# A change to a kernel

A Trainium2 kernel in raw Bass. Each change is traced through the code before it is run; then its result is given, and at the end why.

## The kernel

This version passes the check below. Parts that the changes do not touch are left out, as marked.

~~~python
from contextlib import ExitStack
import concourse.bass as bass
from concourse import mybir
F32 = mybir.dt.float32
BF16 = mybir.dt.bfloat16
I32 = mybir.dt.int32
U32 = mybir.dt.uint32
F32R = mybir.dt.float32r
ALU = mybir.AluOpType
ACT = mybir.ActivationFunctionType
AX = mybir.AxisListType
P = 128
# ... lines 13 to 24 left out
    def sb(self, name, shape, dt=F32):
        return self.stack.enter_context(self.nc.sbuf_tensor(f"{self.name}_{name}", shape, dt))
    def ps(self, name, shape, dt=F32):
        return self.stack.enter_context(self.nc.psum_tensor(f"{self.name}_{name}", shape, dt))
    def sem(self, name):
        self.used.append(self.nc.alloc_semaphore(f"{self.name}_{name}"))
        return self.used[-1]
    def sems(self, name, n):
        return [self.sem(f"{name}{i}") for i in range(n)]
    def block(self):
        return self.stack.enter_context(self.nc.Block())
class Chain:
    def __init__(self, eng, sem, per_tile=0):
        self.eng, self.sem, self.per_tile, self.base, self.n = eng, sem, per_tile, 0, 0
    def at(self, t):
        self.base, self.n = t * self.per_tile, 0
    def __call__(self, ins):
        self.go(ins)
        self.wait(self.n)
    def go(self, ins):
        self.n += 1
        ins.then_inc(self.sem, 1)
    def wait(self, n):
        self.eng.wait_ge(self.sem, self.base + n)
    def end(self):
        assert self.n == self.per_tile, (self.n, self.per_tile)
def tiles(eng, n, stages, ring=2):
    most = max(lag for lag, _ in stages)
    start = -(-(most + ring) // ring) * ring
    stop = start + max(0, (n - 1 - start) // ring) * ring
    def step(s, r):
        for lag, f in stages:
            if not isinstance(s, int) or 0 <= s - lag < n:
                f(s - lag, (r - lag) % ring)
    for s in range(start):
        step(s, s)
    if stop > start:
        with eng.Fori(start // ring, stop // ring) as i:
            for r in range(ring):
                step(i * ring + r, r)
    for s in range(max(start, stop), n + most):
        step(s, s)
def at_least(eng, sem, t, back, scale=1):
    if not isinstance(t, int) or t - back >= 0:
        eng.wait_ge(sem, (t - back + 1) * scale)
def landed(eng, sems, t, j, ring, back=0):
    if not isinstance(t, int) or t - back * ring >= 0:
        eng.wait_ge(sems[j], (t - j + (1 - back) * ring) * (16 // ring))
def landed_n(eng, sems, t, j, ring, n, back=0):
    if not isinstance(t, int) or t - back * ring >= 0:
        eng.wait_ge(sems[j], (t - j + (1 - back) * ring) * (16 * n // ring))
def pair_landed(eng, sems, t, j, n, back=0):
# ... lines 77 to 79 left out
def layer_norm(v, chain, x, st, mv, rows, waited):
    chain(v.bn_stats(st[0:rows, :], x))
    v.sem_inc(waited, 1)
    chain(v.bn_aggr(mv[0:rows, 0:2], st[0:rows, :]))
    chain(v.tensor_scalar(mv[0:rows, 2:3], mv[0:rows, 1:2], EPS, None, ALU.add))
# ... lines 85 to 87 left out
    g.ident = top.sb("ident", [P, P])
    g.ones = top.sb("ones", [P, P])
    g.onesb = top.sb("onesb", [P, P], BF16)
    g.before = top.sb("before", [P, P])
    g.upto = top.sb("upto", [P, P], BF16)
    g.after = top.sb("after", [P, P])
    g.count = top.sb("count", [P, P])
    g.pidx = top.sb("pidx", [P, 1])
    g.minus_half = top.sb("minus_half", [P, 64])
# ... lines 97 to 119 left out
def index_tables(nc, g, place, recD, recS, edge0, src, dst, attr):
    ET, EP, NH, PAD, ZERO, N = g.ET, g.EP, g.NH, g.PAD, g.ZERO, g.N
    E = src.shape[0]
    FULL = E // ET
# ... lines 124 to 141 left out
        pick = ph.sb("pick", [NH, 2, 2, P])
# ... lines 143 to 145 left out
        earlier = ph.sb("earlier", [P, ET, 2])
        place_f = ph.sb("place_f", [P, 2, ET])
        deg = ph.sb("deg", [P, 2, ET])
        norm = ph.sb("norm", [P, 2, ET])
        psH = ph.ps("psH", [P, 2, 512])
        psL = ph.ps("psL", [P, 4, 512])
        psN = ph.ps("psN", [P, 512])
        keyed, padded, loaded, hot, summed, counted, totals, firsts, based, turned = (
            ph.sem(n) for n in ("keyed", "padded", "loaded", "hot", "summed", "counted", "totals", "firsts", "based", "turned"))
        picked, looked, look_step, degrees, norms, setup = (
            ph.sem(n) for n in ("picked", "looked", "look_step", "degrees", "norms", "setup"))
# ... lines 157 to 249 left out
            def take(t, j):
                at_least(v, looked, t, 0)
                chain.at(t)
                at_least(v, look_step, t, 1, 5)
                chain.go(v.tensor_tensor(prod[:, 0:3, :], psL[:, j, 0:3 * P].rearrange("p (c l) -> p c l", l=P),
                                         is_lo[:, 0, t, :].unsqueeze(1).to_broadcast([P, 3, P]), ALU.mult))
                chain.go(v.tensor_tensor(prod[:, 3:5, :], psL[:, 2 + j, 0:2 * P].rearrange("p (c l) -> p c l", l=P),
                                         is_lo[:, 1, t, :].unsqueeze(1).to_broadcast([P, 2, P]), ALU.mult))
                for n in range(2):
                    chain.go(v.scalar_tensor_tensor(same[:, n, :],
                                                    row[:, n, :].rearrange("p (q t) -> p t q", t=ET)[:, t, :],
                                                    keyf[:, n, bass.ds(t, 1)], g.after[:, :], ALU.is_equal, ALU.mult,
                                                    accum_out=earlier[:, t, n:n + 1]))
                chain.wait(2)
                chain.go(v.tensor_reduce(look[:, t, :], prod[:, :, :], AX.X, ALU.add))
                chain.end()
# ... lines 266 to 287 left out
def gcn_tables(nc, g, top):
    ET, EP = g.ET, g.EP
# ... lines 290 to 300 left out
        parts = ph.sb("parts", [1, 2, EP], F32R)
        turned = ph.sb("turned", [ET, 2, P])
        psT = ph.ps("psT", [P, 512])
        loaded, transposed, copied, stored, rows, step_done, one, scanned, high, split, placed = (
            ph.sem(n) for n in ("loaded", "transposed", "copied", "stored", "rows", "step", "one", "scanned", "high",
                                "split", "placed"))
# ... lines 307 to 360 left out
    D, NT, ET, R = g.D, g.NT, g.ET, 8
    assert NT in (2 * ET - 1, 2 * ET)
    with Phase(nc, "stats") as ph:
        xt = ph.sb("xt", [P, R, D])
        xn = ph.sb("xn", [P, R, D])
        xsq = ph.sb("xsq", [P, R, D])
        st = ph.sb("st", [P, R, 6])
        mv = ph.sb("mv", [P, R, 3])
        rstd = ph.sb("rstd", [P, R])
# ... lines 370 to 374 left out
        loaded, stored = ph.sems("loaded", R), ph.sems("stored", R // 2)
        cleared, stat_step, rooted, normed, squared, summed, all_summed, headed, staged, waited = (
            ph.sem(n) for n in ("cleared", "stat_step", "rooted", "normed", "squared", "summed", "all_summed", "headed",
                                "staged", "waited"))
# ... lines 379 to 401 left out
            def norm(t, j):
                r = node_rows(g, t)
                at_least(v, rooted, t, 0)
                at_least(v, summed, t, R)
                v.tensor_scalar(xn[0:r, j, :], xt[0:r, j, :], mv[0:r, j, 0:1], rstd[0:r, j:j + 1],
                                ALU.subtract, ALU.mult).then_inc(normed, 1)
# ... lines 408 to 457 left out
    D, ET, N, R = g.D, g.ET, g.N, 4
    C = D // P
    with Phase(nc, f"gcn{layer}") as ph:
        wt = ph.sb("wt", [P, C, D])
# ... lines 462 to 468 left out
        bias = ph.sb("bias", [P, D])
# ... lines 470 to 476 left out
        idx = ph.sb("idx", [P, R, 1], I32)
        xt = ph.sb("xt", [P, R, D])
        xn = ph.sb("xn", [P, R, D]) if first else xt
        st = ph.sb("st", [P, R, 6])
        mv = ph.sb("mv", [P, R, 3])
        rstd = ph.sb("rstd", [P, R])
# ... lines 483 to 490 left out
        psS = ph.ps("psS", [P, 512])
# ... lines 492 to 494 left out
        landed_x, stored = ph.sems("gathered", R), ph.sems("stored", R)
        weights, summed, moments, rooted_c, scaled, projected_c, ready, prep, vrow = (
            ph.sem(n) for n in ("weights", "summed", "moments", "rooted_c", "scaled", "projected_c", "ready", "prep", "vrow"))
        staged, stat_step, rooted, normed, aggregated, carried, wstaged, projected, rectified, differed, squared, \
            added = (ph.sem(n) for n in ("staged", "stat_step", "rooted", "normed", "aggregated", "carried", "wstaged",
                                              "projected", "rectified", "differed", "squared", "added"))
        high, low, vparts, w_high = ph.sem("high"), ph.sem("low"), ph.sem("vparts"), ph.sem("w_high")
        zeroed, zero_stored, waited = ph.sem("zeroed"), ph.sem("zero_stored"), ph.sem("waited")
# ... lines 503 to 660 left out
            def norm(s, j):
                at_least(v, rooted, s, 0)
                at_least(v, aggregated, s, R)
                v.tensor_scalar(xn[:, j, :], xt[:, j, :], mv[:, j, 0:1], rstd[:, j:j + 1],
                                ALU.subtract, ALU.mult).then_inc(normed, 1)
# ... lines 666 to 686 left out
def route(nc, g, x, W_router, b_router, probs):
    D, NT, N, R = g.D, g.NT, g.N, 4
    C = D // P
    X = W_router.shape[1]
    TT = probs.shape[1]
# ... lines 692 to 694 left out
        idx = ph.sb("idx", [P, R, 1], I32)
        xt = ph.sb("xt", [P, R, D])
        gt = ph.sb("gt", [P, R, D])
        xn = ph.sb("xn", [P, R, D])
        xT = ph.sb("xT", [P, R, D])
        st = ph.sb("st", [P, R, 6])
        mv = ph.sb("mv", [P, R, 3])
        rstd = ph.sb("rstd", [P, R])
        most = ph.sb("most", [P, TT])
        whole = ph.sb("whole", [P, TT])
        psT = ph.ps("psT", [P, 2, 512])
        psR = ph.ps("psR", [P, 2, 512])
        loaded, gathered, stored, nstored = (ph.sems(n, R) for n in ("loaded", "gathered", "stored", "nstored"))
        weights, staged, mixed, stat_step, rooted, normed, turned, copied, routed, taken, waited = (
            ph.sem(n) for n in ("weights", "staged", "mixed", "stat_step", "rooted", "normed", "turned", "copied",
                                "routed", "taken", "waited"))
# ... lines 711 to 766 left out
            def copy(t, j):
                r = node_rows(g, t)
                at_least(act, normed, t, 0)
                act.dma_start(g.xn[bass.ds(t * P, r), :], xn[0:r, j, :]).then_inc(nstored[j], 16)
                at_least(act, turned, t, 0)
                at_least(act, routed, t, R)
                act.copy(xT[:, j, :], psT[:, j % 2, :]).then_inc(copied, 1)
# ... lines 774 to 781 left out
            def mix(t, j):
                landed(v, loaded, t, j, R)
                landed(v, gathered, t, j, R)
                at_least(v, rooted, t, R)
                v.tensor_tensor(xt[:, j, :], xt[:, j, :], gt[:, j, :], ALU.add).then_inc(mixed, 1)
                at_least(v, mixed, t, 0)
                chain.at(t)
                layer_norm(v, chain, xt[:, j, :], st[:, j, :], mv[:, j, :], P, waited)
                chain.end()
            def norm(t, j):
                at_least(v, rooted, t, 0)
                at_least(v, turned, t, R)
                landed(v, nstored, t, j, R, 1)
                v.tensor_scalar(xn[:, j, :], xt[:, j, :], mv[:, j, 0:1], rstd[:, j:j + 1],
                                ALU.subtract, ALU.mult).then_inc(normed, 1)
            def take(t, j):
                at_least(v, routed, t, 0)
                if isinstance(t, int) and t == 0:
                    v.wait_ge(weights, 32)
                v.tensor_tensor(probs[:, t, :], psR[:, j % 2, 0:X], br[:, :], ALU.add).then_inc(taken, 1)
# ... lines 802 to 813 left out
def choose(nc, g, probs, K, upto_tile, in_tile):
    TT, X = probs.shape[1], probs.shape[2]
    Q = P // X
    J = TT // Q
# ... lines 818 to 820 left out
    with Phase(nc, "choose") as ph:
        turned = ph.sb("turned", [P, J, P])
        count = ph.sb("count", [P, 1])
# ... lines 824 to 830 left out
        both = ph.sb("both", [P, 2])
# ... lines 832 to 835 left out
        rank = ph.sb("rank", [P, TT, X])
# ... lines 837 to 843 left out
        summed, summed_sb, prefixed, marked, marks_pe, marks_sb, stored, final = (
# ... lines 845 to 965 left out
def slot_rows(nc, g, K, upto_tile, in_tile, tile_of, rest, row):
    X, TT = upto_tile.shape[1], upto_tile.shape[2]
    Q = tile_of.shape[1]
    S = K // Q
    with Phase(nc, "slots") as ph:
# ... lines 971 to 975 left out
        begun, found_step = ph.sem("begun"), ph.sem("found_step")
        block = ph.block()
        @block.gpsimd
        def _(pool):
            begin = Chain(pool, begun)
# ... lines 981 to 995 left out
def experts(nc, g, K, tile_of, rest, row, W_up, b_up, W_down, b_down):
    D, R, Q, X = g.D, 4, tile_of.shape[1], tile_of.shape[2]
    C = D // P
    GR = X // W_up.shape[0]
    F = W_up.shape[2]
    S = K // Q
    M = -(-F // P)
    FULL = F // P
# ... lines 1004 to 1014 left out
    with Phase(nc, "experts") as ph:
# ... lines 1016 to 1034 left out
        hid = ph.sb("hid", [P, 4, K])
        hid_hi = ph.sb("hid_hi", [P, M, K], F32R)
        hid_lo = ph.sb("hid_lo", [P, M, K], F32R)
        psT = ph.ps("psT", [P, 2, 512])
        psU = ph.ps("psU", [P, U, 512])
        psO = ph.ps("psO", [P, Q, 512])
# ... lines 1041 to 1043 left out
        staged, located, turned, x_high, x_low, up_high, up_low, dn_high, dn_low, upped, activated = (
            ph.sem(n) for n in ("staged", "located", "turned", "x_high", "x_low", "up_high", "up_low", "dn_high",
                                "dn_low", "upped", "activated"))
        hid_low, downed, out_step, waited = (ph.sem(n) for n in ("hid_low", "downed", "out_step", "waited"))
        block = ph.block()
        @block.sync
        def _(sp):
# ... lines 1051 to 1056 left out
            def load(e, j):
# ... lines 1058 to 1064 left out
                for k in range(B):
# ... lines 1066 to 1068 left out
                    whole = [m for m in batch[k] if m < FULL]
# ... lines 1070 to 1109 left out
        def _(pe):
            def turn(e, j, q):
# ... lines 1112 to 1153 left out
        def _(act):
# ... lines 1155 to 1172 left out
            def activate(e, j):
                for m in range(M):
# ... lines 1175 to 1180 left out
                    act.activation(hid_hi[0:width[m], m, :], psU[0:width[m], m % U, 0:K], ACT.Silu,
                                   bias=bup[0:width[m], bass.ds(e // GR, 1), m])
                    act.activation(hid[0:width[m], n, :], psU[0:width[m], m % U, 0:K], ACT.Silu,
                                   bias=bup[0:width[m], bass.ds(e // GR, 1), m]).then_inc(activated, 1)
# ... lines 1185 to 1241 left out
def attention_scores(nc, g, H, Wqkv, bqkv, score, value):
    D, ET = g.D, g.ET
    C, R, DK = D // P, 2, g.D // H
    with Phase(nc, "score") as ph:
# ... lines 1246 to 1249 left out
        bias = ph.sb("bias", [P, 3, D])
        idx = ph.sb("idx", [P, R, 2], I32)
        xt = ph.sb("xt", [P, R, 2, D])
        xn = ph.sb("xn", [P, R, 2, D])
        x_hi = ph.sb("x_hi", [P, R, 2, D], F32R)
        x_lo = ph.sb("x_lo", [P, R, 2, D], F32R)
        st = ph.sb("st", [P, R, 2, 6])
        mv = ph.sb("mv", [P, R, 2, 2])
        ve = ph.sb("ve", [P, R, 2])
        rstd = ph.sb("rstd", [P, R, 2])
# ... lines 1260 to 1262 left out
        psT = ph.ps("psT", [P, 2, 512])
        psP = ph.ps("psP", [P, 6, 512])
        gathered = ph.sems("gathered", R)
        weights, staged, stat_step, rooted, normed, turned, high, low, projected, score_step, waited = (
            ph.sem(n) for n in ("weights", "staged", "stat_step", "rooted", "normed", "turned", "high", "low",
                                "projected", "score_step", "waited"))
# ... lines 1269 to 1282 left out
        def _(pool):
            pool.wait_ge(edges, 16)
            def gather(t, j):
# ... lines 1286 to 1294 left out
            def root(t, j):
# ... lines 1296 to 1300 left out
        def _(pe):
# ... lines 1302 to 1304 left out
            def turn(t, j):
# ... lines 1306 to 1326 left out
        def _(act):
# ... lines 1328 to 1330 left out
            for n in range(3):
                act.copy(w_hi[:, n, :, :], raw[:, n * C:(n + 1) * C, :]).then_inc(w_high, 1)
            def heighten(t, j):
                at_least(act, projected, t, 2, 3)
                at_least(act, turned, t, 0, 2)
                act.copy(x_hi[:, j, :, :], psT[:, :, :]).then_inc(high, 1)
            tiles(act, ET, [(0, heighten)], R)
        @block.vector
        def _(v):
            v.wait_ge(weights, 96)
            v.wait_ge(edges, 16)
            for n in range(3):
                v.wait_ge(w_high, n + 1)
                ins = v.tensor_tensor(w_lo[:, n, :, :], raw[:, n * C:(n + 1) * C, :], w_hi[:, n, :, :], ALU.subtract)
# ... lines 1345 to 1347 left out
            def stats(t, j):
# ... lines 1349 to 1353 left out
                for n in range(2):
                    v.sem_inc(waited, 1)
# ... lines 1356 to 1358 left out
            def norm(t, j):
                at_least(v, rooted, t, 0)
                at_least(v, turned, t, R, 2)
                for n in range(2):
                    ins = v.tensor_scalar(xn[:, j, n, :], xt[:, j, n, :], mv[:, j, n, 0:1], rstd[:, j, n:n + 1],
                                          ALU.subtract, ALU.mult)
                ins.then_inc(normed, 1)
            def lower(t, j):
                at_least(v, high, t, 0)
                v.tensor_tensor(x_lo[:, j, :, :], psT[:, :, :], x_hi[:, j, :, :], ALU.subtract).then_inc(low, 1)
            def take(t, j):
                scores.at(t)
                if isinstance(t, int) and t == 0:
                    v.wait_ge(w_low, 1)
                v.wait_ge(projected, 3 * t + 1)
                scores(v.tensor_tensor(q[:, :], psP[:, j * 3, :], bias[:, 0, :], ALU.add))
                v.wait_ge(projected, 3 * t + 2)
                scores(v.tensor_tensor(k[:, :], psP[:, j * 3 + 1, :], bias[:, 1, :], ALU.add))
                scores(v.tensor_tensor(q[:, :], q[:, :], k[:, :], ALU.mult))
                scores(v.tensor_reduce(dots[:, :], q[:, :].rearrange("p (h d) -> p h d", h=H), AX.X, ALU.add))
                scores(v.tensor_scalar(dots[:, :], dots[:, :], float(DK) ** -0.5, None, ALU.mult))
                scores(v.tensor_tensor(score[:, t, :], dots[:, :], g.edgeS[:, t, 4:12], ALU.add))
                v.wait_ge(projected, 3 * t + 3)
                scores(v.tensor_tensor(value[:, t, :], psP[:, j * 3 + 2, :], bias[:, 2, :], ALU.add))
                scores.end()
            tiles(v, ET, [(4, take), (2, lower), (1, norm), (0, stats)], R)
def attention_weights(nc, g, H, score):
    ET, EP = g.ET, g.EP
    G = 4
    BIG = 1e30
    with Phase(nc, "weigh") as ph:
# ... lines 1390 to 1395 left out
        psT = ph.ps("psT", [P, 2, 512])
        psB = ph.ps("psB", [P, 2, 512])
        inverse = ph.sb("inverse", [P, ET * H])
        turned, copied, shifted, raised, step_done, totalled, back, keys = (
            ph.sem(n) for n in ("turned", "copied", "shifted", "raised", "step", "totalled", "back", "keys"))
# ... lines 1401 to 1403 left out
        def _(sp):
            sp.dma_start(key[:, :], g.rowsS.partition_broadcast(H)).then_inc(keys, 16)
        @block.tensor
        def _(pe):
            for k in range(ET // G):
                if k >= 2:
                    pe.wait_ge(copied, k - 1)
                for m in range(G):
                    mm = pe.transpose(psT[0:H, k % 2, m * P:(m + 1) * P], score[:, k * G + m, :], g.ident[:, :])
                mm.then_inc(turned, 1)
# ... lines 1414 to 1419 left out
        def _(act):
            for k in range(ET // G):
                act.wait_ge(turned, k + 1)
                act.copy(a[:, k * 512:(k + 1) * 512], psT[0:H, k % 2, :]).then_inc(copied, 1)
# ... lines 1424 to 1426 left out
        def _(v):
# ... lines 1428 to 1431 left out
            step(v.tensor_tensor(goes_on[:, 1:EP], key[:, 1:EP], key[:, 0:EP - 1], ALU.is_equal))
            step(v.tensor_scalar(bar[:, 0:EP], goes_on[:, :], -1.0, BIG, ALU.add, ALU.mult))
            before, behind = bar[:, 0:EP], bar[:, 1:EP + 1]
            v.wait_ge(copied, ET // G)
            step(v.tensor_tensor_scan(b[:, :], before, a[:, :], -BIG, ALU.add, ALU.max))
            step(v.tensor_tensor_scan(c[:, ::-1], behind[:, ::-1], b[:, ::-1], -BIG, ALU.add, ALU.max))
            step(v.tensor_tensor(a[:, :], a[:, :], c[:, :], ALU.subtract))
            v.sem_inc(shifted, 1)
# ... lines 1440 to 1442 left out
            v.sem_inc(totalled, 1)
# ... lines 1444 to 1446 left out
def attention_rows(nc, g, H, Wo, bo, weight, value):
    D, ET, R = g.D, g.ET, 4
    C = D // P
    with Phase(nc, "mixv") as ph:
        wt = ph.sb("wt", [P, C, D])
# ... lines 1452 to 1456 left out
        bias = ph.sb("bias", [P, D])
# ... lines 1458 to 1465 left out
        stored = ph.sems("stored", R)
        weights, zeroed, zero_stored, weighted, aggregated, carried, projected, biased = (
            ph.sem(n) for n in ("weights", "zeroed", "zero_stored", "weighted", "aggregated", "carried", "projected",
                                "biased"))
        keys, linked, high, low, w_high, w_low = (
            ph.sem(n) for n in ("keys", "linked", "high", "low", "w_high", "w_low"))
# ... lines 1472 to 1475 left out
        def _(sp):
            sp.dma_start(wt[:, :, :], Wo.rearrange("(c p) n -> p c n", p=P)).then_inc(weights, 16)
            sp.dma_start(bias[:, :], bo.partition_broadcast(P)).then_inc(weights, 16)
            sp.dma_start(key[:, 0:ET, :].rearrange("p t l -> p (t l)"), g.rowsS.partition_broadcast(P)).then_inc(keys, 16)
            sp.wait_ge(weights, 32)
            sp.dma_start(g.attn[g.ZERO:g.ZERO + 1, :], bias[0:1, :]).then_inc(zero_stored, 16)
            def store(s, j):
                at_least(sp, biased, s, 0)
                sp.dma_start(g.attn[bass.ds(tile(s) * P, P), :], row[:, j, :]).then_inc(stored[j], 16)
            tiles(sp, ET, [(0, store)], R)
            for j in range(R):
                sp.wait_ge(stored[j], 16 * (ET // R))
# ... lines 1488 to 1492 left out
        def _(pe):
# ... lines 1494 to 1500 left out
            def project(s, j):
                if isinstance(s, int) and s == 0:
# ... lines 1503 to 1512 left out
        def _(act):
            act.wait_ge(weights, 32)
            act.copy(w_hi[:, :, :], wt[:, :, :]).then_inc(w_high, 1)
            def heighten(s, j):
                at_least(act, carried, s, 0, C)
                at_least(act, projected, s, R)
                act.copy(agg_hi[:, j, :, :], agg[:, j, :, :]).then_inc(high, 1)
            tiles(act, ET, [(0, heighten)], R)
        @block.vector
        def _(v):
# ... lines 1523 to 1525 left out
            v.wait_ge(weights, 32)
            v.wait_ge(w_high, 1)
            v.tensor_tensor(w_lo[:, :, :], wt[:, :, :], w_hi[:, :, :], ALU.subtract).then_inc(w_low, 1)
            v.wait_ge(keys, 16)
            def weigh(s, j):
                at_least(v, aggregated, s, R)
                v.tensor_scalar(same[:, j, :], key[:, tile(s), :], g.edgeS[:, tile(s), 0:1], None, ALU.is_equal)
                v.tensor_tensor(wv[:, j, :].rearrange("p (h d) -> p h d", h=H),
                                value[:, tile(s), :].rearrange("p (h d) -> p h d", h=H),
                                weight[:, tile(s), :].unsqueeze(2).to_broadcast([P, H, D // H]), ALU.mult)\
                    .then_inc(weighted, 1)
            def compare(s, j):
                at_least(v, carried, s, R, C)
                v.tensor_scalar(link[:, j, :], key[:, tile(s), :], key[:, tile(s) + 1, 0:1], None, ALU.is_equal)\
                    .then_inc(linked, 1)
            def carry(s, j):
                at_least(v, aggregated, s, 0)
                at_least(v, carried, s, 1, C)
                at_least(v, linked, s, 0)
                at_least(v, low, s, R)
                for h in range(C):
                    of = zero[:, 0:1] if isinstance(s, int) and s == 0 else agg[:, (j - 1) % R, h, 0:1]
                    v.scalar_tensor_tensor(agg[:, j, h, :], link[:, j, :], of, psA[:, j, h * P:(h + 1) * P],
                                           ALU.mult, ALU.add).then_inc(carried, 1)
            def lower(s, j):
                at_least(v, high, s, 0)
                v.tensor_tensor(agg_lo[:, j, :, :], agg[:, j, :, :], agg_hi[:, j, :, :], ALU.subtract).then_inc(low, 1)
            def add_bias(s, j):
                at_least(v, projected, s, 0)
                landed(v, stored, s, j, R, 1)
# ... lines 1556 to 1567 stand in the diff
        w2t = ph.sb("w2t", [P, HC, D])
# ... lines 1569 to 1623 stand in the diff
                sp.dma_start(xt[0:r, j, :], g.x[bass.ds(t * P, r), :]).then_inc(loaded[j], 16)
# ... lines 1625 to 1656 stand in the diff
            def turn(t, j):
# ... lines 1658 to 1779 stand in the diff
    E = src.shape[0]
    g.EP = -(-E // P) * P
    g.ET = g.EP // P
    g.NT = -(-g.N // P)
    g.NH = g.NT + 1
    g.PAD = g.NH * P - 1
    g.ZERO = g.EP
    def scratch(name, shape):
        return nc.dram_tensor(name, shape, F32, kind="Internal").ap()
    g.recD = scratch("recD", [g.EP + 1, 4])
    g.recS = scratch("recS", [g.EP + 1, 12])
    g.rowsD = scratch("rowsD", [2, g.EP])
    g.rowsS = scratch("rowsS", [g.EP])
    g.attn = scratch("attn", [g.EP + 1, g.D])
    g.conv = [scratch(f"conv{n}", [g.EP + 1, g.D]) for n in range(3)]
    g.x = scratch("x1", [g.N, g.D])
    g.xn = scratch("xn", [g.N, g.D])
    g.marks = scratch("marks", [-(-g.NT // 16) * 16 * 32, 2, P])
    with Phase(nc, "all") as top:
        constants(nc, g, top)
        g.node_row = top.sb("node_row", [P, 2, g.NH], I32)
        with Phase(nc, "gnn0") as mid:
            total = mid.sb("total", [P, g.D])
            square = mid.sb("square", [P, g.D])
            with Phase(nc, "records") as sub:
                place = sub.sb("place", [P, 2, g.ET], I32)
# ... lines 1806 to 1815 left out
        X = w["L0_ffn_W_router"].shape[1]
        Q = P // X
        TT = -(-g.NT // (4 * Q)) * 4 * Q
        K = g.N // X
        with Phase(nc, "ffn0") as mid:
            parts = -(-K // P)
            tile_of, rest, row = (mid.sb(n, [P, parts, X]) for n in ("tile_of", "rest", "row"))
# ... lines 1823 to 1838 left out
        cap = -(-g.N * 5 // 16)
        cap = max(1, min(-(-cap // 128) * 128, g.N))
        top_two(nc, g, out, w["L1_ffn_router_w"], w["L1_ffn_w1"], w["L1_ffn_b1"], w["L1_ffn_w2"], w["L1_ffn_b2"], cap)
# ... lines 1842 to 1859 left out
~~~

## The check

Each version is built for the chip and then run in the instruction-level simulator with its race detector on. The run must end, and the outputs must be finite and agree with the reference within bounds. A version can fail by a data race, a semaphore race, a deadlock, NaN or inf, wrong values, a read of memory that it has not written, or a refusal by the build. The simulator fills memory that was never written with NaN and refuses most reads of bytes that still belong to an earlier tile. The race detector takes semaphore waits and drains, with what follows from them, as order. Queue order serves between TensorE's matmuls and transposes, except in the row-tile case below; on another engine it does not order a compute instruction's write after an earlier compute instruction's read, whatever the distance. It also counts as data races, when nothing orders them, two engines on one PSUM bank and 32-partition quadrant, reads included; two matmuls from different row tiles of one tiling mode into one bank and quadrant; and two Pool instructions in which different Q7 cores both read or both write the same 16 partitions, the cores being counted from each operand's start partition. A wait on an engine's compute instruction covers its earlier compute instructions. Most reads of SBUF or PSUM bytes last written under another tensor's name are refused, padding included.

## Change 1, to the kernel above

~~~diff
--- before.py
+++ after.py
@@ -1556,12 +1556,13 @@
                 v.tensor_tensor(row[:, j, :], psZ[:, j % 2, :], bias[:, :], ALU.add).then_inc(biased, 1)
             tiles(v, ET, [(5, lower), (6, add_bias), (3, carry), (1, compare), (0, weigh)], R)
 def top_two(nc, g, out, router_w, w1, b1, w2, b2, cap):
-    D, NT, N, R = g.D, g.NT, g.N, 8
+    D, NT, N, R, S = g.D, g.NT, g.N, 16, 4
     C = D // P
     X, F = w1.shape[0], w1.shape[2]
     HID = X * F
     A = HID + X
     HC = HID // P
+    K3 = 3 * X
     assert HC * P == HID and X == 8
     with Phase(nc, "two") as ph:
         wt = ph.sb("wt", [P, C, A])
@@ -1569,55 +1570,63 @@
         w2_hi = ph.sb("w2_hi", [P, HC, D], F32R)
         w2_lo = ph.sb("w2_lo", [P, HC, D], F32R)
         b2t = ph.sb("b2t", [X, D])
-        b1t = ph.sb("b1t", [P, HID])
-        idx = ph.sb("idx", [P, R, 1], I32)
+        b2_hi = ph.sb("b2_hi", [X, D], F32R)
+        b2_lo = ph.sb("b2_lo", [X, D], F32R)
+        b2x = ph.sb("b2x", [K3, D], F32R)
+        b1row = ph.sb("b1row", [1, HID])
+        b1rest = ph.sb("b1rest", [1, HID])
+        b1parts = ph.sb("b1parts", [1, 3, A], BF16)
+        b1x = ph.sb("b1x", [3, A], BF16)
+        afterb = ph.sb("afterb", [P, P], BF16)
+        idx = ph.sb("idx", [P, S, 1], I32)
         xt = ph.sb("xt", [P, R, D])
         gt = ph.sb("gt", [P, R, D])
-        xn = ph.sb("xn", [P, R, D])
-        xT = ph.sb("xT", [P, R, D])
-        st = ph.sb("st", [P, R, 6])
-        mv = ph.sb("mv", [P, R, 3])
-        rstd = ph.sb("rstd", [P, R])
-        pre = ph.sb("pre", [P, R, HID])
-        hid = ph.sb("hid", [P, R, HID])
-        scaled = ph.sb("scaled", [P, R, A])
-        h_hi = ph.sb("h_hi", [P, R, HC, P], F32R)
-        h_lo = ph.sb("h_lo", [P, R, HC, P], F32R)
-        weightT = ph.sb("weightT", [X, R, P])
-        top8 = ph.sb("top8", [P, R, 8])
-        at8 = ph.sb("at8", [P, R, 8], U32)
-        gap = ph.sb("gap", [P, R, 1])
-        th = ph.sb("th", [P, R, 1])
-        picked = ph.sb("picked", [P, R, 2, X])
-        more = ph.sb("more", [P, R, X])
-        chosen = ph.sb("chosen", [P, R, X], BF16)
-        before = ph.sb("before", [P, R, X], BF16)
-        share = ph.sb("share", [P, R, X])
-        res = ph.sb("res", [P, R, D])
+        xn = ph.sb("xn", [P, S, D])
+        xT = ph.sb("xT", [P, S, D])
+        st = ph.sb("st", [P, S, 6])
+        mv = ph.sb("mv", [P, S, 3])
+        rstd = ph.sb("rstd", [P, S])
+        shift = ph.sb("shift", [P, S])
+        hid = ph.sb("hid", [P, S, HID])
+        scaled = ph.sb("scaled", [P, S, HID + K3])
+        h_hi = ph.sb("h_hi", [P, S, HC, P], F32R)
+        h_lo = ph.sb("h_lo", [P, S, HC, P], F32R)
+        weightT = ph.sb("weightT", [K3, S, P], F32R)
+        top8 = ph.sb("top8", [P, S, 8])
+        at8 = ph.sb("at8", [P, S, 8], U32)
+        gap = ph.sb("gap", [P, S, 1])
+        th = ph.sb("th", [P, S, 1])
+        picked = ph.sb("picked", [P, S, 2, X])
+        more = ph.sb("more", [P, S, X])
+        chosen = ph.sb("chosen", [P, S, X], BF16)
+        share = ph.sb("share", [P, S, X])
+        weight = ph.sb("weight", [P, S, X])
+        res = ph.sb("res", [P, S, D])
         psT = ph.ps("psT", [P, 2, 512])
         psH = ph.ps("psH", [P, 2, 512])
         psR = ph.ps("psR", [P, 512])
         psS = ph.ps("psS", [P, 512])
         psO = ph.ps("psO", [P, 2, 512])
-        loaded, gathered, stored = (ph.sems(n, R) for n in ("loaded", "gathered", "stored"))
+        loaded, gathered = (ph.sems(n, R) for n in ("loaded", "gathered"))
+        stored = ph.sems("stored", S)
         weights, staged, mixed, stat_step, rooted, normed, turned, copied, hidden, pick_step, bent, curved, ranked = (
             ph.sem(n) for n in ("weights", "staged", "mixed", "stat_step", "rooted", "normed", "turned", "copied",
                                 "hidden", "pick_step", "bent", "curved", "ranked"))
-        scale_step, scaled_turned, scaled_low, scaled_copied, combined, taken, finished, waited, begun, halved = (
-            ph.sem(n) for n in ("scale_step", "scaled_turned", "scaled_low", "scaled_copied", "combined", "taken", "finished",
-                                "waited", "begun", "halved"))
+        scale_step, scaled_turned, scaled_low, scaled_copied, combined, finished, waited, begun, parts, placed, halved, weight_low, prepared = (
+            ph.sem(n) for n in ("scale_step", "scaled_turned", "scaled_low", "scaled_copied", "combined", "finished",
+                                "waited", "begun", "parts", "placed", "halved", "weight_low", "prepared"))
         block = ph.block()
-        PICK, SCALE = 8, 3
+        PICK, SCALE = 6, 5
         @block.sync
         def _(sp):
+            sp.dma_start(b1row[:, :], b1.rearrange("e f -> (e f)").rearrange("(o n) -> o n", o=1)).then_inc(weights, 16)
+            sp.dma_start(b2t[:, :], b2).then_inc(weights, 16)
+            sp.dma_start(w2t[:, :, :], w2.rearrange("e f h -> (e f) h").rearrange("(k p) h -> p k h", p=P))\
+                .then_inc(weights, 16)
             for c in range(C):
                 sp.dma_start(wt[:, c, 0:HID].rearrange("p (e f) -> p e f", f=F),
                              w1[:, c * P:(c + 1) * P, :].rearrange("e p f -> p e f")).then_inc(weights, 16)
             sp.dma_start(wt[:, :, HID:A], router_w.rearrange("(c p) e -> p c e", p=P)).then_inc(weights, 16)
-            sp.dma_start(w2t[:, :, :], w2.rearrange("e f h -> (e f) h").rearrange("(k p) h -> p k h", p=P))\
-                .then_inc(weights, 16)
-            sp.dma_start(b2t[:, :], b2).then_inc(weights, 16)
-            sp.dma_start(b1t[:, :], b1.rearrange("e f -> (e f)").partition_broadcast(P)).then_inc(weights, 16)
             def load(t, j):
                 r = node_rows(g, t)
                 at_least(sp, finished, t, R)
@@ -1625,32 +1634,31 @@
             def store(t, j):
                 r = node_rows(g, t)
                 at_least(sp, finished, t, 0)
-                sp.dma_start(out[bass.ds(t * P, r), :], res[0:r, j, :]).then_inc(stored[j], 16)
-            tiles(sp, NT, [(8, store), (0, load)], R)
-            for j in range(R):
-                sp.wait_ge(stored[j], 16 * len(range(j, NT, R)))
+                sp.dma_start(out[bass.ds(t * P, r), :], res[0:r, j % S, :]).then_inc(stored[j % S], 16)
+            tiles(sp, NT, [(16, store), (0, load)], R)
+            for j in range(S):
+                sp.wait_ge(stored[j], 16 * len(range(j, NT, S)))
         @block.gpsimd
         def _(pool):
             def gather(t, j):
                 at_least(pool, mixed, t, R)
                 landed(pool, gathered, t, j, R, 1)
-                pool.tensor_copy(idx[:, j, :], g.node_row[:, 0, bass.ds(t, 1)]).then_inc(staged, 1)
+                at_least(pool, staged, t, S)
+                pool.tensor_copy(idx[:, j % S, :], g.node_row[:, 0, bass.ds(t, 1)]).then_inc(staged, 1)
                 at_least(pool, staged, t, 0)
                 pool.sem_inc(waited, 1)
                 pool.indirect_dma_start(gt[:, j, :], None, g.attn,
-                                        bass.IndirectOffsetOnAxis(ap=idx[:, j, :], axis=0)).then_inc(gathered[j], 16)
-            def mix(t, j):
-                landed(pool, loaded, t, j, R)
-                landed(pool, gathered, t, j, R)
-                pool.tensor_tensor(xt[:, j, :], xt[:, j, :], gt[:, j, :], ALU.add).then_inc(mixed, 1)
+                                        bass.IndirectOffsetOnAxis(ap=idx[:, j % S, :], axis=0)).then_inc(gathered[j], 16)
             def root(t, j):
                 at_least(pool, stat_step, t, 0, 3)
-                at_least(pool, normed, t, R)
-                pool.tensor_tensor(rstd[:, j:j + 1], mv[:, j, 2:3], g.minus_half[:, 0:1], ALU.pow).then_inc(rooted, 1)
-            def finish(t, j):
-                at_least(pool, taken, t, 0)
-                pool.tensor_tensor(res[:, j, :], res[:, j, :], xt[:, j, :], ALU.add).then_inc(finished, 1)
-            tiles(pool, NT, [(8, finish), (2, root), (0, gather), (1, mix)], R)
+                at_least(pool, normed, t, S)
+                pool.tensor_tensor(rstd[:, j % S:j % S + 1], mv[:, j % S, 2:3], g.minus_half[:, 0:1], ALU.pow)\
+                    .then_inc(rooted, 1)
+                pool.wait_ge(rooted, t * 2 + 1)
+                pool.sem_inc(waited, 1)
+                pool.tensor_scalar(shift[:, j % S:j % S + 1], mv[:, j % S, 0:1], -1.0, rstd[:, j % S:j % S + 1],
+                                   ALU.mult, ALU.mult).then_inc(rooted, 1)
+            tiles(pool, NT, [(4, root), (0, gather)], R)
         @block.tensor
         def _(pe):
             pe.wait_ge(weights, 16 * (C + 4))
@@ -1658,122 +1666,156 @@
                 at_least(pe, normed, t, 0)
                 at_least(pe, copied, t, 2)
                 for c in range(C):
-                    mm = pe.transpose(psT[:, j % 2, c * P:(c + 1) * P], xn[:, j, c * P:(c + 1) * P], g.ident[:, :])
+                    mm = pe.transpose(psT[:, j % 2, c * P:(c + 1) * P], xn[:, j % S, c * P:(c + 1) * P], g.ident[:, :])
                 mm.then_inc(turned, 1)
             def hide(t, j):
                 at_least(pe, copied, t, 0)
                 at_least(pe, pick_step, t, 2, PICK)
+                at_least(pe, curved, t, 2)
+                if isinstance(t, int) and t == 0:
+                    pe.wait_ge(placed, 64)
                 for c in range(C):
-                    mm = pe.matmul(psH[:, j % 2, 0:A], xT[:, j, c * P:(c + 1) * P], wt[:, c, :],
-                                   start=(c == 0), stop=(c == C - 1))
-                mm.then_inc(hidden, 1)
+                    pe.matmul(psH[:, j % 2, 0:A], xT[:, j % S, c * P:(c + 1) * P], wt[:, c, :],
+                              start=(c == 0), stop=False)
+                pe.matmul(psH[:, j % 2, 0:A], g.onesb[0:3, :], b1x[:, :], start=False, stop=True).then_inc(hidden, 1)
             def rank(t, j):
                 at_least(pe, pick_step, t, 0, PICK)
                 at_least(pe, scale_step, t, 1, SCALE)
-                pe.matmul(psR[:, 0:X], g.upto[:, :], chosen[:, j, :], start=True, stop=False)
-                pe.matmul(psR[:, 0:X], g.onesb[:, :], before[:, j, :], start=False, stop=True).then_inc(ranked, 1)
+                first = isinstance(t, int) and t == 0
+                if first:
+                    pe.wait_ge(begun, 1)
+                else:
+                    pe.matmul(psR[:, 0:X], afterb[:, :], chosen[:, (j - 1) % S, :], start=False, stop=False,
+                              skip_group_check=True)
+                pe.matmul(psR[:, 0:X], g.upto[:, :], chosen[:, j % S, :], start=first, stop=True,
+                          skip_group_check=True).then_inc(ranked, 1)
             def turn_scaled(t, j):
                 at_least(pe, scale_step, t, 0, SCALE)
+                at_least(pe, weight_low, t, 0)
                 at_least(pe, scaled_copied, t, 1)
                 at_least(pe, scaled_low, t, 1)
                 for c in range(HC):
-                    pe.transpose(psS[:, c * P:(c + 1) * P], scaled[:, j, c * P:(c + 1) * P], g.ident[:, :])
-                pe.transpose(psS[0:X, HC * P:(HC + 1) * P], scaled[:, j, HID:A], g.ident[:, :]).then_inc(scaled_turned, 1)
+                    pe.transpose(psS[:, c * P:(c + 1) * P], scaled[:, j % S, c * P:(c + 1) * P], g.ident[:, :])
+                pe.transpose(psS[0:K3, HC * P:(HC + 1) * P], scaled[:, j % S, HID:HID + K3], g.ident[:, :])\
+                    .then_inc(scaled_turned, 1)
             def combine(t, j):
                 at_least(pe, scaled_copied, t, 0)
-                at_least(pe, taken, t, 2)
+                at_least(pe, finished, t, 2)
+                at_least(pe, scaled_low, t, 0)
                 if isinstance(t, int) and t == 0:
-                    pe.wait_ge(halved, 2)
-                at_least(pe, scaled_low, t, 0)
+                    pe.wait_ge(halved, 1)
                 for c in range(HC):
-                    pe.matmul(psO[:, j % 2, :], h_hi[:, j, c, :], w2_hi[:, c, :], start=(c == 0), stop=False)
-                    pe.matmul(psO[:, j % 2, :], h_hi[:, j, c, :], w2_lo[:, c, :], start=False, stop=False)
-                    pe.matmul(psO[:, j % 2, :], h_lo[:, j, c, :], w2_hi[:, c, :], start=False, stop=False)
-                pe.matmul(psO[:, j % 2, :], weightT[:, j, :], b2t[:, :], start=False, stop=True).then_inc(combined, 1)
-            tiles(pe, NT, [(4, combine), (3, turn_scaled), (2, rank), (1, hide), (0, turn)], R)
+                    pe.matmul(psO[:, j % 2, :], h_hi[:, j % S, c, :], w2_hi[:, c, :], start=(c == 0), stop=False)
+                    pe.matmul(psO[:, j % 2, :], h_hi[:, j % S, c, :], w2_lo[:, c, :], start=False, stop=False)
+                    pe.matmul(psO[:, j % 2, :], h_lo[:, j % S, c, :], w2_hi[:, c, :], start=False, stop=False)
+                pe.matmul(psO[:, j % 2, :], weightT[:, j % S, :], b2x[:, :], start=False, stop=True).then_inc(combined, 1)
+            tiles(pe, NT, [(10, combine), (6, rank), (4, hide), (2, turn), (8, turn_scaled)], R)
         @block.scalar
         def _(act):
+            act.wait_ge(parts, 2)
+            act.dma_start(b1x[:, :], b1parts[:, :, :]).then_inc(placed, 16)
+            for k, part in enumerate((b2_hi, b2_hi, b2_lo)):
+                act.dma_start(b2x[k * X:(k + 1) * X, :].bitcast(F32), part[:, :].bitcast(F32)).then_inc(placed, 16)
+            def norm(t, j):
+                at_least(act, rooted, t, 0, 2)
+                at_least(act, turned, t, S)
+                act.activation(xn[:, j % S, :], xt[:, j, :], ACT.Identity, bias=shift[:, j % S:j % S + 1],
+                               scale=rstd[:, j % S:j % S + 1]).then_inc(normed, 1)
             def copy(t, j):
                 at_least(act, turned, t, 0)
-                at_least(act, hidden, t, R)
-                act.copy(xT[:, j, :], psT[:, j % 2, :]).then_inc(copied, 1)
+                at_least(act, hidden, t, S)
+                act.copy(xT[:, j % S, :], psT[:, j % 2, :]).then_inc(copied, 1)
+            def curve(t, j):
+                act.wait_ge(pick_step, t * PICK + 3)
+                at_least(act, scale_step, t, S, SCALE)
+                act.activation(hid[:, j % S, :], psH[:, j % 2, 0:HID], ACT.Gelu_apprx_tanh).then_inc(curved, 1)
             def bend(t, j):
-                act.wait_ge(pick_step, t * PICK + 3)
-                act.activation(th[:, j, :], gap[:, j, :], ACT.Tanh, scale=0.5).then_inc(bent, 1)
-                at_least(act, scale_step, t, R, SCALE)
-                act.activation(hid[:, j, :], pre[:, j, :], ACT.Gelu_apprx_tanh).then_inc(curved, 1)
+                at_least(act, pick_step, t, 0, PICK)
+                at_least(act, scale_step, t, S, SCALE)
+                act.activation(th[:, j % S, :], gap[:, j % S, :], ACT.Tanh, scale=0.5).then_inc(bent, 1)
             def copy_scaled(t, j):
                 at_least(act, scaled_turned, t, 0)
-                at_least(act, combined, t, R)
-                act.copy(h_hi[:, j, :, :].rearrange("p c l -> p (c l)"), psS[:, 0:HC * P])
-                act.copy(weightT[:, j, :], psS[0:X, HC * P:(HC + 1) * P]).then_inc(scaled_copied, 1)
-            def take(t, j):
-                at_least(act, combined, t, 0)
-                landed(act, stored, t, j, R, 1)
-                act.copy(res[:, j, :], psO[:, j % 2, :]).then_inc(taken, 1)
-            tiles(act, NT, [(5, take), (3, copy_scaled), (1, bend), (0, copy)], R)
+                at_least(act, combined, t, S)
+                act.copy(h_hi[:, j % S, :, :].rearrange("p c l -> p (c l)"), psS[:, 0:HC * P])
+                act.copy(weightT[:, j % S, :], psS[0:K3, HC * P:(HC + 1) * P]).then_inc(scaled_copied, 1)
+            tiles(act, NT, [(9, copy_scaled), (6, curve), (6, bend), (3, copy), (1, norm)], R)
         @block.vector
         def _(v):
-            begin = Chain(v, begun)
-            begin(v.memset(before[:, 0, :], 0.0))
+            v.tensor_copy(afterb[:, :], g.after[:, :]).then_inc(begun, 1)
+            prep = Chain(v, prepared)
+            prep(v.memset(b1parts[:, :, :], 0.0))
             v.wait_ge(weights, 16 * (C + 4))
-            begin(v.tensor_scalar(w2_hi[:, :, :], w2t[:, :, :], 0.5, None, ALU.mult))
+            prep(v.tensor_copy(b1parts[:, 0, 0:HID], b1row[:, :]))
+            prep(v.tensor_tensor(b1rest[:, :], b1row[:, :], b1parts[:, 0, 0:HID], ALU.subtract))
+            prep(v.tensor_copy(b1parts[:, 1, 0:HID], b1rest[:, :]))
+            prep(v.tensor_tensor(b1parts[:, 2, 0:HID], b1rest[:, :], b1parts[:, 1, 0:HID], ALU.subtract))
+            v.sem_inc(parts, 1)
+            prep(v.tensor_scalar(b2_hi[:, :], b2t[:, :], 0.5, None, ALU.mult))
+            prep(v.scalar_tensor_tensor(b2_lo[:, :], b2t[:, :], 0.5, b2_hi[:, :], ALU.mult, ALU.subtract))
+            v.sem_inc(parts, 1)
+            prep(v.tensor_scalar(w2_hi[:, :, :], w2t[:, :, :], 0.5, None, ALU.mult))
             v.scalar_tensor_tensor(w2_lo[:, :, :], w2t[:, :, :], 0.5, w2_hi[:, :, :], ALU.mult, ALU.subtract)\
                 .then_inc(halved, 1)
-            v.tensor_scalar(b2t[:, :], b2t[:, :], 0.5, None, ALU.mult).then_inc(halved, 1)
             chain = Chain(v, stat_step, 3)
             picks = Chain(v, pick_step, PICK)
             scales = Chain(v, scale_step, SCALE)
             def stats(t, j):
-                at_least(v, rooted, t, R)
+                landed(v, loaded, t, j, R)
+                landed(v, gathered, t, j, R)
+                v.tensor_tensor(xt[:, j, :], xt[:, j, :], gt[:, j, :], ALU.add).then_inc(mixed, 1)
                 at_least(v, mixed, t, 0)
+                at_least(v, rooted, t, S, 2)
                 chain.at(t)
-                layer_norm(v, chain, xt[:, j, :], st[:, j, :], mv[:, j, :], P, waited)
+                layer_norm(v, chain, xt[:, j, :], st[:, j % S, :], mv[:, j % S, :], P, waited)
                 chain.end()
-            def norm(t, j):
-                at_least(v, rooted, t, 0)
-                at_least(v, turned, t, R)
-                v.tensor_scalar(xn[:, j, :], xt[:, j, :], mv[:, j, 0:1], rstd[:, j:j + 1],
-                                ALU.subtract, ALU.mult).then_inc(normed, 1)
             def pick(t, j):
                 at_least(v, hidden, t, 0)
-                at_least(v, curved, t, R)
-                at_least(v, ranked, t, 3)
+                at_least(v, bent, t, S)
+                at_least(v, ranked, t, S - 1)
                 v.sem_inc(waited, 1)
                 picks.at(t)
+                k = j % S
                 logit = psH[:, j % 2, HID:A]
-                picks.go(v.max(top8[:, j, :], logit))
-                picks.go(v.tensor_tensor(pre[:, j, :], psH[:, j % 2, 0:HID], b1t[:, :], ALU.add))
-                picks.wait(1)
-                picks.go(v.tensor_tensor(gap[:, j, :], top8[:, j, 0:1], top8[:, j, 1:2], ALU.subtract))
-                picks(v.max_index(at8[:, j, :], top8[:, j, :], logit))
-                picks(v.tensor_tensor(picked[:, j, :, :], g.count[:, 0:X].unsqueeze(1).to_broadcast([P, 2, X]),
-                                      at8[:, j, 0:2].unsqueeze(2).to_broadcast([P, 2, X]), ALU.is_equal))
-                picks.go(v.tensor_tensor(chosen[:, j, :], picked[:, j, 0, :], picked[:, j, 1, :], ALU.add))
-                picks.go(v.tensor_tensor(more[:, j, :], picked[:, j, 0, :], picked[:, j, 1, :], ALU.subtract))
-                picks.wait(6)
-                picks(v.tensor_tensor(before[:, (j + 1) % R, :], before[:, j, :], chosen[:, j, :], ALU.add))
+                picks(v.max(top8[:, k, :], logit))
+                picks.go(v.tensor_tensor(gap[:, k, :], top8[:, k, 0:1], top8[:, k, 1:2], ALU.subtract))
+                picks(v.max_index(at8[:, k, :], top8[:, k, :], logit))
+                picks(v.tensor_tensor(picked[:, k, :, :], g.count[:, 0:X].unsqueeze(1).to_broadcast([P, 2, X]),
+                                      at8[:, k, 0:2].unsqueeze(2).to_broadcast([P, 2, X]), ALU.is_equal))
+                picks.go(v.tensor_tensor(chosen[:, k, :], picked[:, k, 0, :], picked[:, k, 1, :], ALU.add))
+                picks.go(v.tensor_tensor(more[:, k, :], picked[:, k, 0, :], picked[:, k, 1, :], ALU.subtract))
                 picks.end()
             def scale(t, j):
                 at_least(v, bent, t, 0)
-                at_least(v, scaled_turned, t, R)
+                at_least(v, pick_step, t, 0, PICK)
+                at_least(v, scaled_turned, t, S)
                 scales.at(t)
-                scales(v.scalar_tensor_tensor(share[:, j, :], more[:, j, :], th[:, j, :], chosen[:, j, :],
+                k = j % S
+                scales(v.scalar_tensor_tensor(share[:, k, :], more[:, k, :], th[:, k, :], chosen[:, k, :],
                                               ALU.mult, ALU.add))
                 at_least(v, ranked, t, 0)
                 at_least(v, curved, t, 0)
-                scales(v.scalar_tensor_tensor(scaled[:, j, HID:A], psR[:, 0:X], float(cap), share[:, j, :],
+                scales(v.scalar_tensor_tensor(weight[:, k, :], psR[:, 0:X], float(cap), share[:, k, :],
                                               ALU.is_le, ALU.mult))
-                scales(v.tensor_tensor(scaled[:, j, 0:HID].rearrange("p (e f) -> p e f", f=F),
-                                       hid[:, j, :].rearrange("p (e f) -> p e f", f=F),
-                                       scaled[:, j, HID:A].unsqueeze(2).to_broadcast([P, X, F]), ALU.mult))
+                whole = scaled[:, k, HID:HID + X]
+                scales.go(v.tensor_copy(scaled[:, k, HID:HID + X].bitcast(F32R), weight[:, k, :]))
+                scales.go(v.tensor_copy(scaled[:, k, HID + 2 * X:HID + K3].bitcast(F32R), weight[:, k, :]))
+                scales.go(v.tensor_tensor(scaled[:, k, 0:HID].rearrange("p (e f) -> p e f", f=F),
+                                          hid[:, k, :].rearrange("p (e f) -> p e f", f=F),
+                                          weight[:, k, :].unsqueeze(2).to_broadcast([P, X, F]), ALU.mult))
                 scales.end()
+                v.wait_ge(scale_step, t * SCALE + 3)
+                v.tensor_tensor(scaled[:, k, HID + X:HID + 2 * X], weight[:, k, :], whole, ALU.subtract)\
+                    .then_inc(weight_low, 1)
             def lower(t, j):
                 at_least(v, scaled_copied, t, 0)
-                at_least(v, combined, t, R)
-                v.tensor_tensor(h_lo[:, j, :, :].rearrange("p c l -> p (c l)"), psS[:, 0:HC * P],
-                                h_hi[:, j, :, :].rearrange("p c l -> p (c l)"), ALU.subtract).then_inc(scaled_low, 1)
-            tiles(v, NT, [(5, lower), (4, scale), (3, pick), (1, norm), (0, stats)], R)
+                at_least(v, combined, t, S)
+                v.tensor_tensor(h_lo[:, j % S, :, :].rearrange("p c l -> p (c l)"), psS[:, 0:HC * P],
+                                h_hi[:, j % S, :, :].rearrange("p c l -> p (c l)"), ALU.subtract).then_inc(scaled_low, 1)
+            def finish(t, j):
+                at_least(v, combined, t, 0)
+                landed(v, stored, t, j % S, S, 1)
+                v.tensor_tensor(res[:, j % S, :], psO[:, j % 2, :], xt[:, j, :], ALU.add).then_inc(finished, 1)
+            tiles(v, NT, [(11, finish), (7, scale), (9, lower), (5, pick), (0, stats)], R)
 def program(nc, x, src, dst, edge_attr_8, out, **w):
     g = Shared()
     g.N, g.D = x.shape
~~~

### Trace

1. Hunks in order.
   - Constants: R 8→16, new S=4, K3=24.
   - Buffers: `b1t`, `pre`, `before` go. `b2_hi/b2_lo/b2x`, `b1row/b1rest/b1parts/b1x`, `afterb`, `shift`, `weight` come. `xt`, `gt` have ring 16; the rest have ring 4.
   - Semaphores: `stored` has S; `taken` goes; `parts`, `placed`, `weight_low`, `prepared` come. PICK=6, SCALE=5.
   - SP: weight loads reordered, store lag 16.
   - Pool: `mix` and `finish` leave; `shift` joins `root`.
   - PE: bias matmul in `hide`, running `psR`, K3-row weights.
   - ACT: `norm`, and gelu read from `psH`.
   - Vector: bias splits, `mix` inside `stats`, new `scale`, `finish`.

2. Space and counts. `psT` assigned whole into `xT` gives D=512, so C=4, and `A <= 512` gives HC<=3. The five old D-wide rings took 5·8·2 KiB = 80 KiB. Now `xt`+`gt` take 64 KiB and `xn`, `xT`, `res` 24 KiB, while `hid`, `h_hi`, `h_lo`, `scaled` halve. Growth is small. PSUM is still 2+2+1+1+2 = 8 banks. `weights`: b1row, b2t, w2t, four w1 pieces and the router make 8 = C+4, as both waits ask.

3. `idx[:, j % S, :]` is rewritten at gather(4) while the DMA of gather(0) may read it, and `at_least(pool, staged, t, S)` covers only the copy. Is there another order? In Pool step 4, `root(0)` comes first and waits `stat_step >= 3`. Vector raises that only after `landed(v, gathered, 0, 0, R)`. So the gather of t-4 has landed before `idx` is rewritten, on every trip.

4. Root. `rooted` gets 2 per tile; `wait_ge(rooted, t*2+1)` orders `rstd` before `shift`. `norm(t)` waits 2(t+1). Slot reuse: `root(t)` waits `normed` t-4, and `stats(t)` waits `rooted` 2(t-3) before rewriting `mv`. The value is rstd·x − mean·rstd, the same function. Both operands are SBUF, legal on Pool.

5. `xt` and `gt`. `landed` with ring 16 uses 16//16=1: t=0 gives 16, t=16 gives 32. `load(t)` waits `finished` t-15; `finish` is the last reader and `combined` lies behind `normed`. `gather` waits `mixed`. The last tile loads only `r` rows while stats read all P. Those rows need an earlier tile in that slot, thus NT>16 or N a multiple of 128; `node_rows` and N are not printed.

6. `res` and `stored`. `landed(v, stored, t, j % S, S, 1)` gives 4·(t − j%4): t=4 waits 16, t=5 waits 16 on slot 1. Store(t-4) sits in SP step t+12, after load(t+11), which needs only `finished` t-4, that is, finish(t-5). No cycle. The drain `16*len(range(j, NT, S))` matches.

7. `psH` has readers on two engines: pick reads columns HID:A, curve reads 0:HID of the same bank. Do they overlap? `curve` waits `t*PICK + 3`; pick's order is max 1, gap 2, max_index 3, and nothing later touches `psH`. The Trainium skill makes ACT/DVE reads of one bank and quadrant a collision; here they are separated. `hide(t)` waits both pick_step and `curved` of t-2. Closed.

8. Pick ring. Pick(t) rewrites `chosen[t%4]`, read by rank(t-4) and, as the previous tile, by rank(t-3). `at_least(v, ranked, t, S - 1)` needs t-2 ranks, so rank(t-3) is done. `gap` waits `bent` t-4. `picked`/`more` readers of t-4 were waited in scale(t-4), which waits all 6 steps and is issued two steps earlier.

9. Running rank. t=0: start=True, upto·chosen(0). t=1 adds after·chosen(0), then upto·chosen(1). The earlier use of `g.after` counts earlier lanes, so it is the strict complement of upto, and the two sum to all ones. The definitions are left out. Only one start in that bank, and the Trainium skill says a matmul without it adds where the bit is set. rank(t) waits scale_step of t-1, so Vector has read `psR`. `begun` covers `afterb`.

10. Bias parts. `b1parts` is memset whole, then split into three bf16 parts with waits between; router columns stay zero. `parts` reaches 2 after the b2 split too. Four DMAs make `placed` 64, awaited in hide(0). `b1x[3,A]` from `[1,3,A]` has equal element counts; whether the builder wants equal shapes is not shown. The F32 bitcasts on both sides of the `b2x` copies make them plain copies, which an ACT queue may issue; the Trainium skill reserves casts for GpSimd.

11. Scale. share 1, weight 2, two copies 3 and 4, product 5: the end assertion holds. `wait_ge(scale_step, t*SCALE + 3)` precedes the read of `whole`. `turn_scaled` waits both `scale_step` and `weight_low`. At t, `scaled_turned` of t-4 protects `scaled` and `weight` from their old readers. Rows w_hi, w_lo, w_hi meet b_hi, b_hi, b_lo: the three-term product, and 0.5 stays in both weights and bias.

12. Remaining banks. `psS` goes to copy_scaled, then lower, by `scaled_copied`; turn_scaled waits both. `psO`: combine(t) waits `finished` t-2. `psT`: only ACT reads, and turn waits `copied` t-2. `halved` 1 comes after `w2_hi`, since prep waits it and w2_lo carries the increment.

13. Deadlock, by steps. Vector t+5 pick(t) needs PE t+4 hide(t), which needs ACT t+3 copy(t). Ahead of hide, rank(t-2) needs scale(t-3) at Vector t+4. That needs rank(t-3) at PE t+3 and bend(t-3) at ACT t+3. PE t+3 turn_scaled(t-5) needs lower(t-6) at Vector t+3, which needs copy_scaled(t-6) at ACT t+3, from PE t+2. hide(t-1) at PE t+3 needs curve(t-3) at ACT t+3, from pick at Vector t+2. Finish(t), Vector t+11, needs combine at PE t+10, from lower at Vector t+9. Each edge points backwards. ACT's opening wait on `parts` needs only Vector preparation.

14. Weighing: no printed line fails. The riskiest new access is the short `idx` ring, closed by `at_least(pool, stat_step, t, 0, 3)` ahead of each gather. The shared `psH` bank is closed by the `+ 3` wait. What remains open is unseen: the row count with ring 16, and build rules for the `b1x` and `b2x` copies. The forecast is a pass.

Verdict before the run: it passes the check (chance of passing: 77 in 100).

### Result

The version passed the check. It also gave the right result on a Trainium2 chip.

## Why change 1 passed

A near version failed with a data race:

~~~text
PsumBankConflict: PSUM bank conflict (core 0): DVE READ(two_psH) and the earlier Activation READ(two_psH) both use PSUM bank 2, partitions 0-31, and nothing orders them: the earlier instruction is Activation instruction #1899 and engine DVE is only synchronized with Activation instructions through #1895.
Prior Instruction I-23417 : ACT Activation wait:S[two_hidden]>=1 out=[dt.float32@two_hid_set:[[1024, 128], [1, 256]]] in=[dt.float32@two_psH_set:[[1024, 128], [1, 256]], 0, 1, 0] func=ActivationFunctionType.Gelu_apprx_tanh  update:S[two_curved]++1
[cut]
~~~

From that version to this one:

~~~diff
--- before.py
+++ after.py
@@ -1656,4 +1656,5 @@
                     .then_inc(rooted, 1)
                 pool.wait_ge(rooted, t * 2 + 1)
+                pool.sem_inc(waited, 1)
                 pool.tensor_scalar(shift[:, j % S:j % S + 1], mv[:, j % S, 0:1], -1.0, rstd[:, j % S:j % S + 1],
                                    ALU.mult, ALU.mult).then_inc(rooted, 1)
@@ -1726,5 +1727,5 @@
                 act.copy(xT[:, j % S, :], psT[:, j % 2, :]).then_inc(copied, 1)
             def curve(t, j):
-                at_least(act, hidden, t, 0)
+                act.wait_ge(pick_step, t * PICK + 3)
                 at_least(act, scale_step, t, S, SCALE)
                 act.activation(hid[:, j % S, :], psH[:, j % 2, 0:HID], ACT.Gelu_apprx_tanh).then_inc(curved, 1)
@@ -1738,5 +1739,5 @@
                 act.copy(h_hi[:, j % S, :, :].rearrange("p c l -> p (c l)"), psS[:, 0:HC * P])
                 act.copy(weightT[:, j % S, :], psS[0:K3, HC * P:(HC + 1) * P]).then_inc(scaled_copied, 1)
-            tiles(act, NT, [(9, copy_scaled), (6, bend), (5, curve), (3, copy), (1, norm)], R)
+            tiles(act, NT, [(9, copy_scaled), (6, curve), (6, bend), (3, copy), (1, norm)], R)
         @block.vector
         def _(v):
~~~

The place most likely to break is `psH`, which now has two reading engines. Vector's `max` and `max_index` read `psH[:, j % 2, HID:A]`, and ACT's gelu reads `psH[:, j % 2, 0:HID]` in the same bank. `act.wait_ge(pick_step, t * PICK + 3)` keeps them apart: `max`, `gap` and `max_index` are pick's first three increments, and no later pick instruction reads `psH`. On the other side, `hide` waits for `pick_step` and `curved` of two tiles back.

The near version had `at_least(act, hidden, t, 0)` there, the same event that releases pick. Its message shows that case: instruction #1899 is the `Gelu_apprx_tanh` on `psH`, 256 columns, waiting only `two_hidden>=1`. It conflicts in bank 2 with a DVE read of `two_psH`, likely pick(0)'s `max` or `max_index`; the printed part of the message does not name that read's instruction.

The rule that two engines may not touch one bank and quadrant unordered, reads included, is in the stated check, and the Trainium skill's PSUM page says the same: a ScalarE read with a VectorE read raises the error even at disjoint columns. The kernel before the change had only Vector read `psH`; ACT took `pre`. The near version on a chip: not run.

The trace in hindsight. Step 7 decided it: it asked whether the two readers overlap and closed it with the `+ 3` wait.

Step 13 has a false phrase, "Each edge points backwards": four of its own edges stay in the same step number (PE t+4 to Vector t+4, PE t+3 to Vector t+3, Vector t+3 to ACT t+3, PE t+3 to ACT t+3). These chains still end in earlier steps, so the absence of a cycle stands. It also leaves out the Pool edges.

Step 2's "Growth is small" is false as well. With the 256 columns that the message shows for `hid`, the phase's SBUF shrinks: dropping `pre` and `b1t` and shortening the other rings frees more than the new buffers and the 8 KiB of D-wide rings add.

Step 9 rested on left-out definitions of `g.after` and `g.upto`, and step 5 on `node_rows` and N. The pass settles for the build the `b1x` and `b2x` copies of step 10, and for these inputs the row count of step 5 and the running rank.

To carry over. When a change lets a second engine read a PSUM bank directly, check that one engine's wait covers the other's last read of that bank, even at disjoint columns; a shared wait on the matmul that filled it orders neither reader against the other.
